# A change to a kernel

A Trainium2 kernel in raw Bass. Each change is traced through the code before it is run; then its result is given, and at the end why.

## The inputs

The reference program's inputs, by name, type and shape:

~~~text
x: float32 [625, 768]
src: int32 [20000]
dst: int32 [20000]
L0_gnn_W1s: float32 [768, 768]
L0_gnn_b1s: float32 [768]
L0_gnn_W1d: float32 [768, 768]
L0_gnn_b1d: float32 [768]
L0_gnn_attn1: float32 [8, 96]
L0_gnn_ln1_w: float32 [768]
L0_gnn_ln1_b: float32 [768]
L0_gnn_Wos: float32 [768, 768]
L0_gnn_bos: float32 [768]
L0_gnn_Wod: float32 [768, 768]
L0_gnn_bod: float32 [768]
L0_gnn_attno: float32 [1, 768]
L0_gnn_lno_w: float32 [768]
L0_gnn_lno_b: float32 [768]
L0_ffn_gate_w: float32 [768, 16]
L0_ffn_gate_b: float32 [16]
L0_ffn_fc1_w: float32 [16, 768, 1536]
L0_ffn_fc1_b: float32 [16, 1536]
L0_ffn_ln_w: float32 [16, 1536]
L0_ffn_ln_b: float32 [16, 1536]
L0_ffn_fc2_w: float32 [16, 1536, 768]
L0_ffn_fc2_b: float32 [16, 768]
~~~

## The kernel

This version passes the check below. Parts that the changes do not touch are left out, as marked.

~~~python
import concourse.bass as bass
from concourse import mybir
from contextlib import ExitStack, contextmanager
F32 = mybir.dt.float32
F16 = mybir.dt.float16
F32R = mybir.dt.float32r
I32 = mybir.dt.int32
ALU = mybir.AluOpType
ACT = mybir.ActivationFunctionType
AX = mybir.AxisListType
N, D, E_GNN = 625, 768, 20000
P, T = 125, 5
COLS = E_GNN // P
GROUPS = T * T
EB = 128
NQ, NQI = 256, 192
KD = D // 128
HALF = D // 2
SLOPE, EPS = 0.2, 1e-5
ABSENT = -1e30
G = 8
OCTETS = -(-((E_GNN + GROUPS * (EB - 1)) // EB) // G)
MIN_OCTETS = -(-(-(-E_GNN // EB)) // G)
INFLIGHT = 5
FOUR, BUFS = 4, 4
APART = ((0, 112), (112, P))
BESIDE, EVERY = 5, 5
LAST_COLUMN = (GROUPS - 1) * P + (GROUPS - 1) // 4 * 12
X, FF = 16, 1536
TOP = 3
KF = FF // 128
S = 128
SHARED = (N + S - 1) // S
MAXT = SHARED + (N * TOP + X * (S - 1)) // S
MINT = SHARED + (N * TOP + S - 1) // S
NTAB = MAXT + 1
@contextmanager
def stage(nc):
    used = []
    def sem(name):
        used.append(nc.alloc_semaphore(name))
        return used[-1]
    with ExitStack() as memory:
        yield memory, sem
        nc.clear_and_free_semaphores(used)
        nc.all_engine_barrier()
class Chain:
    def __init__(self, engine, sem):
        self.engine, self.sem, self.n = engine, sem, 0
    def __call__(self, ins):
        self.n += 1
        ins.then_inc(self.sem, 1)
        self.engine.wait_ge(self.sem, self.n)
def gnn_moe(nc, a, out):
    top = ExitStack()
    with top:
        def sb(name, shape, dt=F32, ctx=top):
            return ctx.enter_context(nc.sbuf_tensor(name, shape, dt))
        def dram(name, shape, dt=F32):
            return nc.dram_tensor(name, shape, dt, kind="Internal").ap()
        psum = top.enter_context(nc.psum_tensor("psum", [128, 8 * 512], F32))
# ... lines 62 to 66 left out
        before = sb("before", [P, P])
# ... lines 68 to 74 left out
def row_stats(nc, chain, src, width, stats, mv):
    parts = width // (384 if width == D else 512)
    step = width // parts
    for c in range(parts):
        last = nc.vector.bn_stats(stats[:, c, :], src[:, c * step:(c + 1) * step])
        if c < parts - 1:
            last.then_inc(chain.sem, 1)
            chain.n += 1
    chain(last)
    chain(nc.vector.bn_aggr(mv, stats[:, 0:parts, :].rearrange("p c s -> p (c s)")))
def graph_layers(nc, a, gnn, sb, dram, psum, bank, x_rows, ident, eps, before, ones):
    def gb(name, shape, dt=F32):
        return sb(name, shape, dt, gnn)
# ... lines 88 to 105 left out
    def inputs(k):
        p = ("W1s", "W1d", "b1s", "b1d", "attn1", "ln1_w", "ln1_b") if k == 0 else \
            ("Wos", "Wod", "bos", "bod", "attno", "lno_w", "lno_b")
        return [a["L0_gnn_" + n] for n in p]
# ... lines 110 to 112 left out
    def node_tiles(pe, q):
        word = pe.value_load(tile_words[0:1, bass.ds(q, 1)], min_val=0, max_val=36 * (64 ** 4 - 1) // 63)
        return [[((word >> (6 * u + 3 * side)) & 7).with_bounds(min_val=0, max_val=T - 1) for side in range(2)]
                for u in range(4)]
    def last_octet_of(eng):
        return eng.value_load(last_octet[0:1, 0:1], min_val=(MIN_OCTETS - 1) | 1, max_val=(OCTETS - 1) | 1)
# ... lines 119 to 122 left out
    for k in range(2):
        H = heads[k]
        HD = D // H
# ... lines 126 to 189 left out
        lin_row = sb(f"lin_row{k}", [128, H, N], F32, kept)
# ... lines 191 to 195 left out
        with stage(nc) as (project, sem):
# ... lines 197 to 218 left out
            def product(n):
                t, c = divmod(n, 2)
                return fs[:, t, :] if c == 0 else fd[:, t % 2, :]
            def half_bank(m):
                return bank[7] if k == 0 else bank[m % 4]
            ROOM = 1 if k == 0 else 4
            TAB_SET = 32 * (T + 1)
            def octets_after(m):
                return range(m * OCTETS // (2 * T), (m + 1) * OCTETS // (2 * T))
            def early_bank(m):
                return bank[(2, 3, 6, 7)[m % 4]]
# ... lines 230 to 304 left out
                def source_product(m):
                    t, h = divmod(m, 2)
                    pe.wait_ge(xT_ok, 2 * T)
                    pe.wait_ge(w_in[0], 16)
                    if m >= 4:
                        pe.wait_ge(early_copied, m - 3)
                    for kk in range(KD):
                        last = nc.tensor.matmul(early_bank(m)[0:P, 0:HALF], xT[:, kk, t * P:(t + 1) * P],
                                                weights[:, 0, kk, h * HALF:(h + 1) * HALF],
                                                start=(kk == 0), stop=(kk == KD - 1))
                    last.then_inc(early_ok, 1)
# ... lines 316 to 338 left out
            def order_act(act):
# ... lines 340 to 356 left out
                for n in range(2 * T):
                    act.wait_ge(turned, n + 1)
                    t, h = divmod(n, 2)
                    nc.scalar.copy(xT[:, 3 * h:3 * h + 3, t * P:(t + 1) * P],
                                   bank[6 + n % 2][:, 0:3 * P].rearrange("p (k n) -> p k n", k=3)).then_inc(xT_ok, 1)
                def copy_source(m):
                    t, h = divmod(m, 2)
                    act.wait_ge(early_ok, m + 1)
                    nc.scalar.copy(fs[0:P, t, h * HALF:(h + 1) * HALF], early_bank(m)[0:P, 0:HALF]).then_inc(early_copied, 1)
                for m in range(BESIDE - 1):
                    copy_source(m)
# ... lines 368 to 370 left out
                for i in range(COLS // FOUR):
# ... lines 372 to 376 left out
                    nc.scalar.activation(to_item[:, i % BUFS, 1, :], away_item[:, i % 2, :], ACT.Relu,
                                         scale=-1.0, bias=1.0).then_inc(item_hot_act, 1)
                    if i % EVERY == 1 and BESIDE - 1 + i // EVERY < 2 * T:
                        copy_source(BESIDE - 1 + i // EVERY)
                act.wait_ge(permuted, COLS // FOUR)
                for e in range(2):
                    nc.scalar.copy(col[:, e, 0:NQI], bank[e][:, 0:NQI]).then_inc(col_ok, 1)
                for e in range(2):
                    nc.scalar.copy(col16[:, e, :], bank[e][:, 0:NQI]).then_inc(col_ok, 1)
                act.wait_ge(row_turned, 1)
                nc.scalar.copy(row16[:].rearrange("q b e -> q (b e)"), bank[2][:]).then_inc(row_ok, 1)
            def order_dve(dve):
                link = Chain(dve, o_chain)
# ... lines 390 to 520 left out
                def tile_word():
                    link(nc.vector.scalar_tensor_tensor(out=item_tile[0:1, 0, :], in0=item_tile[0:1, 1, :], scalar=8.0,
                                                        in1=item_tile[0:1, 0, :], op0=ALU.mult, op1=ALU.add))
                    by_quad = item_tile[0:1, 0, :].rearrange("o (g u) -> o g u", u=4)
                    link(nc.vector.tensor_copy(words_f[:], by_quad[:, :, 0]))
                    for u in range(1, 4):
                        link(nc.vector.scalar_tensor_tensor(out=words_f[:], in0=by_quad[:, :, u], scalar=float(64 ** u),
                                                            in1=words_f[:], op0=ALU.mult, op1=ALU.add))
                    link(nc.vector.tensor_copy(tile_words[:], words_f[:]))
# ... lines 530 to 545 left out
            def hots(dve, o):
                if o >= 2:
                    dve.wait_ge(counted, o - 1)
                for e in range(2):
                    four = [EB, G // FOUR, P, FOUR]
                    last = nc.vector.tensor_tensor(hot[:, o % 2, e], iota_n.unsqueeze(1).to_broadcast(four),
                                                   col16[:, e, o * G:(o + 1) * G].rearrange("e (w u) -> e w u", u=FOUR)
                                                   .unsqueeze(2).to_broadcast(four), ALU.is_equal)
                last.then_inc(hot_ok, 1)
            def count(pe, o):
                words = [pe.value_load(column_words[0:1, 4 * o + v:4 * o + v + 1], min_val=0,
                                       max_val=LAST_COLUMN * 4097) for v in range(4)]
                pe.wait_ge(hot_ok, o + 1)
                for u in range(G):
                    word = words[u // 2]
                    at = ((word >> 12) if u % 2 else (word & 4095)).with_bounds(min_val=0, max_val=LAST_COLUMN)
                    last = nc.tensor.matmul(psum[0:P, bass.ds(at, P)], hot[:, o % 2, 1, u // FOUR, :, u % FOUR],
                                            hot[:, o % 2, 0, u // FOUR, :, u % FOUR],
                                            start=False, stop=False, skip_group_check=True)
                last.then_inc(counted, 1)
            with nc.Block() as block:
# ... lines 567 to 587 left out
                    def _(pool):
                        order_pool(pool)
                @block.scalar
                def _(act):
# ... lines 592 to 596 left out
                    if k == 1:
                        for n in range(2 * T):
                            act.wait_ge(turned, n + 1)
                            t, h = divmod(n, 2)
                            nc.scalar.copy(xT[:, 3 * h:3 * h + 3, t * P:(t + 1) * P],
                                           bank[4 + n % 4][:, 0:3 * P].rearrange("p (k n) -> p k n", k=3)
                                           ).then_inc(xT_ok, 1)
                    else:
                        act.wait_ge(tab_set, TAB_SET)
                    for n in range(2 * T):
                        t, c = divmod(n, 2)
                        if k == 1:
                            act.wait_ge(proj_read, 2 * (n + 1))
                        elif c == 0:
                            act.wait_ge(fs_ok, t + 1)
                        else:
                            act.wait_ge(proj_read, 2 * (t + 1))
                        nc.scalar.copy(parts[c][0][:, t, :], product(n)).then_inc(hi_ok, 1)
                    if k == 0:
                        act.wait_ge(counted, OCTETS)
                        for b in range(4):
                            nc.scalar.copy(flat[0:P, b * 500:(b + 1) * 500], bank[b][0:P, 0:500]).then_inc(copied, 1)
                        act.wait_ge(copied, 4)
                @block.tensor
                def _(pe):
                    if k == 0:
                        order_pe(pe)
                    for n in range(2 * T) if k == 1 else ():
                        t, h = divmod(n, 2)
                        if n >= 4:
                            pe.wait_ge(xT_ok, n - 3)
# ... lines 628 to 639 left out
                    for n in range(2 * T) if k == 1 else range(1, 2 * T, 2):
                        t, c = divmod(n, 2)
                        pe.wait_ge(xT_ok, 2 * t + 2)
                        pe.wait_ge(w_in[c], 16)
# ... lines 644 to 656 left out
                def _(dve):
# ... lines 658 to 668 left out
                    def low_part(n):
                        t, c = divmod(n, 2)
                        dve.wait_ge(hi_ok, n + 1)
                        nc.vector.tensor_tensor(parts[c][1][:, t, :], product(n), parts[c][0][:, t, :].bitcast(F32),
                                                ALU.subtract).then_inc(lo_ok, 1)
                    def linear_part(t):
                        link(nc.vector.tensor_tensor(prod[:], fs[:, t, :], attn_s[0:P, 0, :], ALU.mult))
                        nc.vector.tensor_reduce(lin[:, t, :], prod[:].rearrange("p (h d) -> p h d", h=H),
                                                AX.X, ALU.add).then_inc(lin_ok, 1)
                    for n in range(2 * T):
                        t, c = divmod(n, 2)
                        if k == 0 and c == 0:
                            dve.wait_ge(early_copied, 2 * t + 2)
                            nc.vector.tensor_tensor(fs[0:P, t, :], fs[0:P, t, :], vecs[0:P, 0, :], ALU.add).then_inc(fs_ok, 1)
# ... lines 683 to 688 left out
                        for h in range(2):
                            m = 2 * n + h if k == 1 else 2 * t + h
                            dve.wait_ge(proj_ok, m + 1)
                            if c == 1 and t >= 2 and h == 0:
                                dve.wait_ge(lo_ok, n - 3)
                                dve.wait_ge(hi_ok, n - 3)
                            nc.vector.tensor_tensor(product(n)[:, h * HALF:(h + 1) * HALF], half_bank(m)[0:P, 0:HALF],
                                                    vecs[0:P, c, h * HALF:(h + 1) * HALF], ALU.add).then_inc(proj_read, 1)
                            if h == 0 and n:
                                low_part(n - 1)
                            if h == 1 and c == 0:
                                dve.wait_ge(proj_read, m + 1)
                                if t:
# ... lines 702 to 708 left out
                    if k == 0:
                        dve.wait_ge(counted, OCTETS)
                        for b in range(4, 7):
                            width = min(500, T * N - b * 500)
                            link(nc.vector.tensor_copy(flat[0:P, b * 500:b * 500 + width], bank[b][0:P, 0:width]))
        with stage(nc) as (attend, sem):
            edges = ExitStack()
            pick = sb(f"pick{k}", [P, 4, 2, 2 * EB], F32R, edges)
            away = sb(f"away{k}", [P, 2, 4 * EB], F32, edges)
            rows = sb(f"rows{k}", [128, 4, 4 * EB], F16, edges)
            relu = sb(f"relu{k}", [EB, 4, 2 * D], F32, edges)
            logit = sb(f"logit{k}", [EB, G, H], F32, edges)
            idx = sb(f"idx{k}", [EB, G], I32, edges)
            row_in = [sem(f"row_in{k}{i}") for i in range(2)]
            go_act = sem(f"go_act{k}")
            (go, away_ok, pick_ok, z_ok, z_used, logit_ok, idx_ok) = (
                sem(f"{s}{k}") for s in ("go", "away_ok", "pick_ok", "z_ok", "z_used", "logit_ok", "idx_ok"))
            scattered = [sem(f"scattered{k}{u}") for u in range(G)]
            landed, lin_in = sem(f"landed{k}"), sem(f"lin_in{k}")
            A_PAIR = 1 if H > 1 else 2
            BY_ACT = 4 if H > 1 else 0
            if BY_ACT:
                act_sums = sem("act_sums")
            def edges_sp(sp):
                last = last_octet_of(sp)
                sp.sem_inc(landed, 1)
                for u in range(G):
                    sp.wait_ge(scattered[u], 16)
                    sp.sem_inc(landed, 1)
                for lo, hi in APART:
                    sp.dma_start(lin_row[lo:hi].rearrange("p h s -> p (h s)"),
                                 lin_tab[k].rearrange("h s -> (h s)").partition_broadcast(hi - lo)).then_inc(lin_in, 16)
                with sp.Fori(1, last + 1) as g:
                    for u in range(G):
                        sp.wait_ge(scattered[u], (g + 1) * 16)
                        sp.sem_inc(landed, 1)
                sp.wait_ge(lin_in, 32)
                sp.wait_ge(go_act, 2)
            def edges_pool(pool):
                def indices(half, g, again):
                    if again:
                        pool.wait_ge(landed, g * G + half * 4 - 3)
                    nc.gpsimd.tensor_copy(idx[:, half * 4:half * 4 + 4],
                                          slot_row[:, bass.ds(g * G + half * 4, 4)]).then_inc(idx_ok, 1)
                def scatter(u, g, done):
                    n = g * G + u
                    pool.wait_ge(idx_ok, g * 2 + u // 4 + 1)
                    if H > 1:
                        pool.wait_ge(logit_ok, g * 4 + u // 2 + 1)
                        if u % 2:
                            pool.wait_ge(act_sums, (g * 4 + u // 2 + 1) * BY_ACT)
                    else:
                        pool.wait_ge(z_used, n + 1)
                    pool.wait_ge(landed, done)
                    nc.gpsimd.sem_inc(go, 1)
                    nc.gpsimd.indirect_dma_start(
                        logit_tab[k], bass.IndirectOffsetOnAxis(ap=idx[:, u:u + 1], axis=0),
                        logit[:, u, :], None).then_inc(scattered[u], 16)
                last = last_octet_of(pool)
                indices(0, 0, False)
                indices(1, 0, False)
                for u in range(G):
                    scatter(u, 0, pool.value_load(landed_by[0:1, u:u + 1], min_val=1, max_val=G + 1))
                    if u == 6:
                        indices(0, 1, True)
                with pool.Fori(1, last + 1) as g:
                    word = pool.value_load(landed_words[0:1, bass.ds(g, 1)], min_val=0, max_val=8 ** G - 1)
                    for u in range(G):
                        since = ((word >> (3 * u)) & 7).with_bounds(min_val=0, max_val=7)
                        scatter(u, g, since + (g * G + u - 4))
                        if u == 2:
                            indices(1, g, True)
                        if u == 6:
                            indices(0, g + 1, True)
                pool.wait_ge(landed, last * G + G + 1)
                pool.sem_inc(go, 1)
            def edges_pe(pe):
                def sums(i, j, tiles, again):
                    pe.wait_ge(pick_ok, j + 1)
                    if again:
                        pe.wait_ge(z_used, (j - 1) * A_PAIR)
                    for v in range(2):
                        to = 3 * (i % 2) * 512 + v * D
                        for lo, hi in (((0, 512), (512, D)) if v == 0 else ((0, 256), (256, D))):
                            for side in range(2):
                                for half in range(2):
                                    last = nc.tensor.matmul(
                                        psum[0:EB, to + lo:to + hi], pick[:, i, v, side * EB:(side + 1) * EB],
                                        parts[side][half][:, bass.ds(tiles[2 * (i % 2) + v][side], 1), lo:hi]
                                        .rearrange("p o d -> p (o d)"),
                                        start=(side == 0 and half == 0), stop=(side == 1 and half == 1))
                    last.then_inc(z_ok, 1)
                last = last_octet_of(pe)
                def octet(g, again):
                    for i in range(4):
                        if i % 2 == 0:
                            tiles = node_tiles(pe, g * 2 + i // 2)
                        sums(i, g * 4 + i, tiles, again or i >= 2)
                octet(0, False)
                octet(1, True)
                with pe.Fori(1, (last >> 1) + 1) as h:
                    octet((h * 2).with_bounds(min_val=2, max_val=NQI // G - 2), True)
                    octet((h * 2 + 1).with_bounds(min_val=3, max_val=NQI // G - 1), True)
            def edges_act(act):
                def load_rows(i, j):
                    act.dma_start(rows[:, i:i + 2, :].rearrange("p i e -> p (i e)"),
                                  row_tab[bass.ds(j * 2, 4), :].rearrange("v e -> (v e)")
                                  .partition_broadcast(128)).then_inc(row_in[i // 2], 16)
                def late_sums(i, j):
                    act.wait_ge(logit_ok, j + 1)
                    for c in range(BY_ACT):
                        h = H - BY_ACT + c
                        at = D + h * HD
                        nc.scalar.activation(relu[:, i, at:at + HD], relu[:, i, at:at + HD], ACT.Copy,
                                             accum_out=logit[:, 2 * i + 1, h:h + 1]).then_inc(act_sums, 1)
                def picks(i, j, g, again):
                    act.wait_ge(row_in[i // 2], (g + 1) * 16)
                    nc.scalar.activation(away[:, i % 2, :], rows[0:P, i, :], ACT.Abs,
                                         bias=minus_node[:]).then_inc(away_ok, 1)
                    act.wait_ge(away_ok, j + 1)
                    if i % 2:
                        load_rows(i - 1, j + 3)
                    if again:
                        act.wait_ge(z_ok, j - 3)
                    nc.scalar.activation(pick[:, i].rearrange("p v e -> p (v e)"), away[:, i % 2, :], ACT.Relu,
                                         scale=-1.0, bias=1.0).then_inc(pick_ok, 1)
# ... lines 835 to 847 left out
                for i in range(2):
                    act.wait_ge(row_in[i], last * 16 + 32)
                    act.sem_inc(go_act, 1)
            def edges_dve(dve):
                def weigh(i, j, again):
                    dve.wait_ge(z_ok, j + 1)
                    if again:
                        dve.wait_ge(logit_ok, j - 3)
                        dve.wait_ge(act_sums, (j - 3) * BY_ACT)
                    nc.vector.scalar_tensor_tensor(
                        out=relu[:, i, :].rearrange("p (v d) -> p v d", v=2),
                        in0=psum[0:EB, 3 * (i % 2) * 512:3 * (i % 2) * 512 + 2 * D].rearrange("p (v d) -> p v d", v=2),
                        scalar=0.0, in1=attn_s[:, 1:2, :].to_broadcast([128, 2, D]),
                        op0=ALU.max, op1=ALU.mult).then_inc(z_used, 1)
                def head_sums(i, j, again):
                    dve.wait_ge(z_used, j + 1)
                    if again:
                        dve.wait_ge(landed, 2 * (j - 3) + 1)
                    here = 2 * H - BY_ACT
                    nc.vector.tensor_reduce(logit[:, 2 * i:2 * i + 2, :].rearrange("p v h -> p (v h)")[:, 0:here],
                                            relu[:, i, 0:here * HD].rearrange("p (h d) -> p h d", h=here),
                                            AX.X, ALU.add).then_inc(logit_ok, 1)
                def dots(i, j, again):
                    dve.wait_ge(z_ok, j + 1)
                    if again:
                        dve.wait_ge(z_used, 2 * (j - 3))
                    for v in range(2):
                        if again:
                            dve.wait_ge(landed, 2 * (j - 4) + v + 2)
                        at = 3 * (i % 2) * 512 + v * D
                        last = nc.vector.scalar_tensor_tensor(
                            out=relu[:, i, v * D:(v + 1) * D], in0=psum[0:EB, at:at + D], scalar=0.0,
                            in1=attn_s[:, 1, :], op0=ALU.max, op1=ALU.mult, accum_out=logit[:, 2 * i + v, :])
                        last.then_inc(z_used, 1)
# ... lines 882 to 887 left out
                    with dve.Fori(1, last + 1) as g:
                        for i in range(4):
                            weigh(i, g * 4 + i, True)
                            head_sums((i + 3) % 4, g * 4 + i - 1, True)
                    head_sums(3, last * 4 + 3, True)
                else:
                    for i in range(4):
                        dots(i, i, False)
                    with dve.Fori(1, last + 1) as g:
                        for i in range(4):
                            dots(i, g * 4 + i, True)
            edges.close()
            layer.close()
            HEADS, RING = T * H, max(2 * H, 4)
            LEAD, AHEAD = (4, 3) if H > 1 else (2, 1)
            pair = sb(f"pair{k}", [P, 2, N, H], F32, attend)
            prob = sb(f"prob{k}", [P, RING, N], F32, attend)
            probT = sb(f"probT{k}", [P, 2, T, P], F32, attend)
            least = sb(f"least{k}", [P, RING], F32, attend)
            den = sb(f"den{k}", [P, RING], F32, attend)
            rden = sb(f"rden{k}", [P, H], F32, attend)
            o = sb(f"o{k}", [P, 2, D], F32, attend)
            o_neg = sb(f"o_neg{k}", [P, 2, D], F32, attend)
            pair_in = [sem(f"pair_in{k}{u}") for u in range(2)]
            x_in_again, shifted, normed = sem(f"x_in_again{k}"), sem(f"shifted{k}"), sem(f"normed{k}")
            if k == 1:
                x_and_b = sb("x_and_b", [P, T, D], F32, attend)
            (sum_ok, exp_ok, prob_ok, turned, probT_ok, summed, achain, neg_ok, elu_ok, std_ok, mul_ok, var_ok,
             added, o_used) = (
                sem(f"{s}{k}") for s in ("sum_ok", "exp_ok", "prob_ok", "p_turned", "probT_ok", "summed", "achain",
                                         "neg_ok", "elu_ok", "std_ok", "mul_ok", "a_var_ok", "added", "o_used"))
            def attend_sp(sp):
                tab = logit_tab[k][0:N * N, :].rearrange("(t p s) h -> t p (s h)", t=T, p=P)
                for t in range(T):
                    if t >= 2:
                        sp.wait_ge(sum_ok, (t - 1) * H)
                    if t == 1:
                        sp.wait_ge(pair_in[0], 32)
                    for lo, hi in APART:
                        sp.dma_start(pair[lo:hi, t % 2].rearrange("p s h -> p (s h)"),
                                     tab[t, lo:hi, :]).then_inc(pair_in[t % 2], 16)
                if k == 1:
                    for lo, hi in APART:
                        sp.dma_start(x_and_b[lo:hi], a["x"].rearrange("(t p) d -> p t d", p=P)[lo:hi]
                                     ).then_inc(x_in_again, 16)
            def attend_pool(pool):
                for t in range(T):
                    pool.wait_ge(mul_ok, 2 * t + 2)
                    if t >= 2:
                        pool.wait_ge(o_used, t - 1)
                    nc.gpsimd.tensor_scalar(o_neg[:, t % 2, :], o[:, t % 2, :], 0.0, None, ALU.min).then_inc(neg_ok, 1)
                    if k == 0:
                        pool.wait_ge(elu_ok, t + 1)
                        nc.gpsimd.tensor_tensor(x_rows[:, t, :], x_rows[:, t, :], o_neg[:, t % 2, :],
                                                ALU.add).then_inc(added, 1)
            def attend_pe(pe):
                def turn(n):
                    b = 4 + 2 * (n % 2)
                    pe.wait_ge(prob_ok, n + 1)
                    if n >= 2:
                        pe.wait_ge(probT_ok, 2 * (n - 1))
                    for c in range(T):
                        to = bank[b][0:P, c * P:(c + 1) * P] if c < 4 else bank[b + 1][0:P, 0:P]
                        last = nc.tensor.transpose(to, prob[:, n % RING, c * P:(c + 1) * P], ident[0:P, 0:P])
                    last.then_inc(turned, 1)
                def weighted_sum(n):
                    t, h = divmod(n, H)
                    pe.wait_ge(probT_ok, 2 * (n + 1))
                    if t >= 2 and h == 0:
                        pe.wait_ge(mul_ok, 2 * (t - 1))
                    for lo, w in ([(h * HD, HD)] if H > 1 else [(0, HALF), (HALF, HALF)]):
                        for c in range(T):
                            last = nc.tensor.matmul(
                                bank[2 * (t % 2) + lo // HALF][0:P, lo % HALF:lo % HALF + w],
                                probT[:, n % 2, c, :], fs[:, c, lo:lo + w], start=(c == 0), stop=(c == T - 1))
                    last.then_inc(summed, 1)
                turn(0)
                for n in range(HEADS):
                    if n + 1 < HEADS:
                        turn(n + 1)
                    weighted_sum(n)
            def attend_act(act):
                def exps(n):
                    act.wait_ge(sum_ok, n + 1)
                    nc.scalar.activation(prob[:, n % RING, :], prob[:, n % RING, :], ACT.Exp, scale=-1.0,
                                         bias=least[:, n % RING:n % RING + 1]).then_inc(exp_ok, 1)
                def copy_turned(n):
                    act.wait_ge(turned, n + 1)
                    if n >= 2:
                        act.wait_ge(summed, n - 1)
                    b = 4 + 2 * (n % 2)
                    nc.scalar.copy(probT[:, n % 2, 0:4, :].rearrange("p c q -> p (c q)"),
                                   bank[b][0:P, 0:4 * P]).then_inc(probT_ok, 1)
                    nc.scalar.copy(probT[:, n % 2, 4, :], bank[b + 1][0:P, 0:P]).then_inc(probT_ok, 1)
                def elu(t):
                    act.wait_ge(neg_ok, t + 1)
                    nc.scalar.activation(o_neg[:, t % 2, :], o_neg[:, t % 2, :], ACT.Exp).then_inc(elu_ok, 1)
                for n in range(AHEAD):
                    exps(n)
                for n in range(HEADS):
                    t, h = divmod(n, H)
                    if n + AHEAD < HEADS:
                        exps(n + AHEAD)
                    copy_turned(n)
                    if H > 1 and t and h == 5:
                        elu(t - 1)
                    if H == 1 and t >= 2:
                        elu(t - 2)
                for t in range(T - 1 if H > 1 else T - 2, T):
                    elu(t)
                act.wait_ge(var_ok, 1)
                nc.scalar.activation(std[:], mv[:, :, 1], ACT.Sqrt, bias=eps[0:P, :]).then_inc(std_ok, 1)
            def attend_dve(dve):
                link = Chain(dve, achain)
                def sums(n):
                    t, h = divmod(n, H)
                    if h == 0:
                        dve.wait_ge(pair_in[t % 2], 32 * (t // 2 + 1))
                    if n >= RING:
                        dve.wait_ge(turned, n - RING + 1)
                    nc.vector.tensor_tensor_reduce(prob[:, n % RING, :], pair[:, t % 2, :, h], lin_row[0:P, h, :],
                                                   1.0, -2 * ABSENT, ALU.add, ALU.min,
                                                   least[:, n % RING:n % RING + 1]).then_inc(sum_ok, 1)
                def weigh(n):
                    dve.wait_ge(exp_ok, n + 1)
                    nc.vector.tensor_tensor_reduce(prob[:, n % RING, :], prob[:, n % RING, :], counts[0:P, n // H, :],
                                                   1.0, 0.0, ALU.mult, ALU.add,
                                                   den[:, n % RING:n % RING + 1]).then_inc(prob_ok, 1)
                def scale(t):
                    dve.wait_ge(prob_ok, (t + 1) * H)
                    at = t * H % RING
                    link(nc.vector.tensor_scalar(rden[:], den[:, at:at + H], 1e-30, None, ALU.max))
                    link(nc.vector.reciprocal(rden[:], rden[:]))
                    dve.wait_ge(summed, (t + 1) * H)
                    for c in range(2):
                        hh = max(H // 2, 1)
                        by = rden[:, (c * hh) % H:(c * hh) % H + hh]
                        nc.vector.tensor_tensor(
                            o[:, t % 2, c * HALF:(c + 1) * HALF].rearrange("p (h d) -> p h d", h=hh),
                            bank[2 * (t % 2) + c][0:P, 0:HALF].rearrange("p (h d) -> p h d", h=hh),
                            by.unsqueeze(2).to_broadcast([P, hh, HALF // hh]), ALU.mult).then_inc(mul_ok, 1)
                def finish(t):
# ... lines 1030 to 1039 left out
                    link(nc.vector.scalar_tensor_tensor(out=x_rows[:, t, :], in0=x_rows[:, t, :], scalar=mv[:, t, 0:1],
                                                        in1=vecs[0:P, 3, :], op0=ALU.subtract, op1=ALU.mult))
                for n in range(LEAD):
                    sums(n)
                for n in range(HEADS):
                    t, h = divmod(n, H)
                    if n + LEAD < HEADS:
                        sums(n + LEAD)
                    weigh(n)
                    if H > 1:
                        if t and h == 3:
                            scale(t - 1)
                        if t and h == 7:
                            finish(t - 1)
                    else:
# ... lines 1055 to 1081 left out
                def _(sp):
                    edges_sp(sp)
                    attend_sp(sp)
                @block.gpsimd
                def _(pool):
                    edges_pool(pool)
                    attend_pool(pool)
                @block.tensor
                def _(pe):
                    edges_pe(pe)
                    attend_pe(pe)
                @block.scalar
                def _(act):
                    edges_act(act)
                    attend_act(act)
                @block.vector
                def _(dve):
                    edges_dve(dve)
                    attend_dve(dve)
        kept.close()
def mixture(nc, a, out, moe, sb, dram, bank, x_space, x_rows, ident, eps, before, ones):
    def mb(name, shape, dt=F32):
        return sb(name, shape, dt, moe)
# ... lines 1105 to 1117 left out
    RAW = 3
    EARLY, LATE = range(RAW), range(RAW, KD)
# ... lines 1120 to 1132 left out
    def first_part(c):
        return nc.scalar.copy(w1_hi[:, c, :], w1_in_rows[:, c % RAW, :])
    def second_part(c):
        return nc.vector.tensor_tensor(w1_lo[:, c, :], w1_in_rows[:, c % RAW, :], w1_hi[:, c, :].bitcast(F32),
                                       ALU.subtract)
    with stage(nc) as (ff, sem):
        def fb(name, shape, dt=F32):
            return sb(name, shape, dt, ff)
# ... lines 1141 to 1198 left out
        row_in = [sem(f"row_in{u}") for u in range(2)]
        tokens_in, idx_ok, xg_in, y_out, go = (sem(s) for s in ("tokens_in", "idx_ok", "xg_in", "y_out", "e_go"))
        out_idx_in, y_ok = sem("out_idx_in"), sem("y_ok")
        w1_used, w2_used, x_turned, xgT_ok, h_turned, hT_ok = (
# ... lines 1203 to 1208 left out
        with nc.Block() as block:
            def final_tile(eng):
                return eng.value_load(last_tile[0:1, 0:1], min_val=MINT - 1 - SHARED, max_val=MAXT - 1 - SHARED) + SHARED
            def group_of(eng, j):
                return eng.value_load(tile_group[0:1, bass.ds(j, 1)], min_val=0, max_val=X)
            @block.sync
            def _(sp):
                def load_w1(e, g):
                    for c in range(KD):
                        sp.wait_ge(w1_ok, g * KD + c + 1 - RAW)
                        sp.sem_inc(go_sp, 1)
                        sp.dma_start(w1_in_rows[:, c % RAW, :], fc1_w[bass.ds(e, 1), c * 128:(c + 1) * 128, :]
                                     .rearrange("o p n -> (o p) n")).then_inc(w1_in[c], 16)
                def load_w2(e, before):
                    for c in range(KD):
                        sp.wait_ge(w2_used, before * KD + c + 1)
                        sp.sem_inc(go_sp, 1)
                        sp.dma_start(w2[:, 2 * c:2 * c + 2, :], fc2_w[bass.ds(e, 1), c * 256:(c + 1) * 256, :]
                                     .rearrange("o (k p) n -> (o p) k n", p=128)).then_inc(w2_in[c], 16)
                def row_of(table, g, top):
                    return sp.value_load(table[0:1, bass.ds(g, 1)], min_val=0, max_val=top)
                for c in EARLY:
                    sp.dma_start(w1_in_rows[:, c, :], fc1_w[0, c * 128:(c + 1) * 128, :]).then_inc(w1_in[c], 16)
# ... lines 1232 to 1282 left out
            def _(pool):
                def load_row(j, n, of, again):
                    e = 0 if isinstance(of, int) and of < SHARED else \
                        pool.value_load(tile_expert[0:1, bass.ds(of, 1)], min_val=0, max_val=X - 1)
                    if again:
                        pool.wait_ge(spread, 4 * j + n - 1)
                        pool.sem_inc(go, 1)
                    v = (fc1_b, ln_w, ln_b, fc2_b)[n]
                    nc.gpsimd.dma_start(row[:, n % 2, 0:v.shape[1]], v[bass.ds(e, 1), :]).then_inc(row_in[n % 2], 16)
                def spread_row(j, n, again):
                    if again:
                        used, times = ((biased, 3 * j), (centred, j), (hn_ok, j), (y_sb, 2 * (j - 1)))[n]
                        pool.wait_ge(used, times)
                    pool.wait_ge(row_in[n % 2], 16 * (2 * j + n // 2 + 1))
                    nc.gpsimd.sem_inc(go, 1)
                    width = (FF, FF, FF, D)[n]
                    nc.gpsimd.partition_broadcast(all_rows[:, n * FF:n * FF + width], row[:, n % 2, 0:width]).then_inc(spread, 1)
                def gather(j, again):
                    if again:
                        pool.wait_ge(x_turned, j - SHARED)
                    nc.gpsimd.tensor_copy(slot_idx[:], tokens[:, bass.ds(j - SHARED, 1), :]
                                          .rearrange("s o i -> s (o i)")).then_inc(idx_ok, 1)
                    pool.wait_ge(idx_ok, j - SHARED + 1)
                    nc.gpsimd.sem_inc(go, 1)
                    nc.gpsimd.indirect_dma_start(xg[:], None, token_rows,
                                                 bass.IndirectOffsetOnAxis(ap=slot_idx[:, 0:1], axis=0)).then_inc(xg_in, 16)
                def add_rows(j):
                    pool.wait_ge(y_ok, j + 1)
                    nc.gpsimd.sem_inc(go, 1)
                    nc.gpsimd.indirect_dma_start(out, bass.IndirectOffsetOnAxis(ap=out_idx[:, 0:1], axis=0),
                                                 y[:], None, bounds_check=N - 1, oob_is_err=False,
                                                 compute_op=ALU.add).then_inc(y_out, 16)
                def scatter_choices(ns):
                    for n in ns:
                        t, c = divmod(n, TOP)
                        if t:
                            pool.wait_ge(scattered[c], 16 * t)
                        at = c * T + t
                        nc.gpsimd.indirect_dma_start(
                            choice_token[c], bass.IndirectOffsetOnAxis(ap=slot_i[:, at:at + 1], axis=0),
                            choice[:, c, t, :], None).then_inc(scattered[c], 16)
                def tile(j, before, again, add=True):
# ... lines 1325 to 1332 left out
                    spread_row(j, 2, again)
                    if isinstance(j, int) and j + 1 == SHARED:
                        pool.wait_ge(tables_ok, 1)
                        pool.wait_ge(tokens_in, 16)
                        pool.wait_ge(token_out, 48)
                    load_row(j + 1, 0, j + 1, True)
                    if isinstance(j, int) and j + 1 == SHARED:
                        gather(j + 1, False)
                    spread_row(j, 3, again)
# ... lines 1342 to 1372 left out
                pool.wait_ge(row_in[1], 16 * (2 * (end + 1) + 1))
                pool.sem_inc(go, 1)
                load_row(end + 1, 3, end, False)
                pool.wait_ge(y_sb, 2 * end)
# ... lines 1377 to 1386 left out
                def turn_tokens(j, again):
                    pe.wait_ge(xg_in, 16 * (j - SHARED + 1))
                    for c in range(KD):
                        last = nc.tensor.transpose(bank[5 + c // 4][:, (c % 4) * S:(c % 4 + 1) * S],
                                                   xg[:, c * 128:(c + 1) * 128], ident[:])
                    last.then_inc(x_turned, 1)
# ... lines 1393 to 1405 left out
                def turn_hidden(j):
                    pe.wait_ge(hn_ok, j + 1)
                    pe.wait_ge(xgT_ok, 2 * (j + 2))
                    pe.wait_ge(xgT_lo_ok, 2 * (j + 2))
                    for b in range(3):
                        for u in range(4):
                            c = 4 * b + u
                            last = nc.tensor.transpose(bank[5 + b][:, u * S:(u + 1) * S],
                                                       h[:, c * 128:(c + 1) * 128], ident[:])
                        last.then_inc(h_turned, 1)
# ... lines 1416 to 1429 left out
                def turn_rows():
                    for n in range(2 * T):
                        t, half = divmod(n, 2)
                        pe.wait_ge(xf_ok, t + 1)
                        if n >= 4:
                            pe.wait_ge(xfT_ok, n - 3)
                        for u in range(3):
                            c = 3 * half + u
                            last = nc.tensor.transpose(bank[3 + n % 4][:, u * P:(u + 1) * P],
                                                       xf[:, t, c * 128:(c + 1) * 128], ident[0:P, 0:P])
                        last.then_inc(x_turned_ok, 1)
                def scores():
                    pe.wait_ge(g_in, 32)
                    for t in range(T):
                        pe.wait_ge(xfT_ok, 2 * t + 2)
                        for c in range(KD):
                            last = nc.tensor.matmul(bank[7][0:P, t * X:(t + 1) * X], xfT[:, c, t * P:(t + 1) * P],
                                                    gw[:, c, :], start=(c == 0), stop=(c == KD - 1))
                    last.then_inc(score_ok, 1)
                def positions():
                    pe.wait_ge(consts, 2)
                    pe.wait_ge(sel_ok, 1)
                    for t in range(T):
                        for c in range(t + 1):
                            nc.tensor.matmul(bank[3][0:P, HALF + t * X:HALF + (t + 1) * X],
                                             before16[:] if c == t else ones16[:],
                                             sel[:, c, :], start=(c == 0), stop=(c == t))
                    for c in range(T):
                        last = nc.tensor.matmul(bank[4][0:P, HALF:HALF + X], ones16[:], sel[:, c, :],
                                                start=(c == 0), stop=(c == T - 1))
                    last.then_inc(pos_ok, 1)
# ... lines 1461 to 1486 left out
            def _(act):
                def copy_tokens(j):
                    if isinstance(j, int) and j < SHARED:
                        if j:
                            act.wait_ge(w1_used, j * KD)
                        at = slice(j * S, min((j + 1) * S, N))
                        for lo, hi in ((0, 4), (4, KD)):
                            nc.scalar.copy(xgT_hi[:, lo:hi, 0:at.stop - at.start], xfT[:, lo:hi, at]).then_inc(xgT_ok, 1)
                        return
                    act.wait_ge(x_turned, j - SHARED + 1)
                    act.wait_ge(w1_used, j * KD)
                    nc.scalar.copy(xgT_hi[:, 0:4, :].rearrange("p k s -> p (k s)"), bank[5][:]).then_inc(xgT_ok, 1)
                    nc.scalar.copy(xgT_hi[:, 4:6, :].rearrange("p k s -> p (k s)"), bank[6][:, 0:2 * S]).then_inc(xgT_ok, 1)
                def first_parts(g, slices, tiles):
                    for c in slices:
                        act.wait_ge(w1_in[c], 16 * (g + 1))
                        act.wait_ge(w1_used, (tiles - 1) * KD + c + 1)
                        first_part(c).then_inc(w1_hi_ok, 1)
                def hidden(j):
                    for b in range(3):
                        act.wait_ge(biased, 3 * j + b + 1)
                        nc.scalar.activation(h[:, b * 512:(b + 1) * 512], h[:, b * 512:(b + 1) * 512],
                                             ACT.Gelu).then_inc(gelu_ok, 1)
                    act.wait_ge(aggr_ok, j + 1)
                    nc.scalar.activation(std[:], mv[:, 1:2], ACT.Sqrt, bias=eps[:]).then_inc(std_ok, 1)
                def copy_hidden(j, again):
                    for b in range(3):
                        act.wait_ge(h_turned, 3 * j + b + 1)
                        if again:
                            act.wait_ge(w2_used, j * KD)
                        nc.scalar.copy(hT[:, 4 * b:4 * b + 4, :].rearrange("p k s -> p (k s)"),
                                       bank[5 + b][:]).then_inc(hT_ok, 1)
                def load_out_slots(j, again):
                    if again:
                        act.wait_ge(y_out, 16 * j)
                    act.dma_start(out_idx[:], slot_token[bass.ds(j * S, S), :]).then_inc(out_idx_in, 16)
                def shared_parts(slices):
                    for c in slices:
                        act.wait_ge(w1_in[c], 16)
                        if c >= RAW:
                            act.wait_ge(w1_ok, c + 1 - RAW)
                        first_part(c).then_inc(w1_hi_ok, 1)
# ... lines 1529 to 1579 left out
                def second_parts(g, slices, tiles):
                    for c in slices:
                        dve.wait_ge(w1_hi_ok, g * KD + c + 1)
                        dve.wait_ge(w1_used, (tiles - 1) * KD + c + 1)
                        second_part(c).then_inc(w1_ok, 1)
# ... lines 1585 to 1627 left out
                def output(j, again, last=False):
                    dve.wait_ge(spread, 4 * (j + 1) + (1 if last else 4))
                    dve.wait_ge(w2_used, KD * (j + 1))
                    if again:
                        dve.wait_ge(y_out, 16 * j)
                    for b in range(2):
                        nc.vector.tensor_tensor(y[:, b * HALF:(b + 1) * HALF], bank[3 + b][:, 0:HALF],
                                                all_rows[:, 3 * FF + b * HALF:3 * FF + (b + 1) * HALF], ALU.add).then_inc(y_sb, 1)
                    dve.wait_ge(y_sb, 2 * (j + 1))
                    dve.wait_ge(out_idx_in, 16 * (j + 1))
                    nc.vector.tensor_scalar(y[:], y[:], out_idx[:, 1:2].bitcast(F32), None, ALU.mult).then_inc(y_ok, 1)
# ... lines 1639 to 1738 left out
                def merge():
                    dve.wait_ge(parts_in, 16 * TOP)
                    for c in range(1, TOP):
                        link(nc.vector.tensor_tensor(parts[:, 0], parts[:, 0], parts[:, c], ALU.add))
                    link(nc.vector.tensor_scalar(is_real[:], parts[:, 0, :, 1], 0.0, None, ALU.is_gt))
                    link(nc.vector.tensor_tensor(first_f[:], parts[:, 0, :, 0], spare_f[:], ALU.subtract))
                    link(nc.vector.tensor_tensor(first_f[:], first_f[:], is_real[:], ALU.mult))
                    link(nc.vector.tensor_tensor(first_f[:], first_f[:], spare_f[:], ALU.add))
                    link(nc.vector.tensor_copy(first_i[:, :, 1].bitcast(F32), parts[:, 0, :, 1]))
                    nc.vector.tensor_copy(first_i[:, :, 0], first_f[:]).then_inc(merged, 1)
# ... lines 1749 to 1768 left out
                def shared_parts(slices):
                    for c in slices:
                        dve.wait_ge(w1_hi_ok, c + 1)
                        second_part(c).then_inc(w1_ok, 1)
# ... lines 1773 to 1792 left out
def kernel(**inputs):
# ... lines 1794 to 1799 left out
    for name in inputs:
        v = _np.ascontiguousarray(inputs[name])
        arrays[f"in_{name}"] = v
        args[name] = nc.dram_tensor(f"in_{name}", v.shape, _mybir.dt.from_np(v.dtype), kind="ExternalInput").ap()
    out = nc.dram_tensor("out_0", (N, D), F32, kind="ExternalOutput").ap()
# ... lines 1805 to 1808 left out
~~~

## The check

Each version is built for the chip and then run in the instruction-level simulator with its race detector on. The run must end, and the outputs must be finite and agree with the reference within bounds. A version can fail by a data race, a semaphore race, a deadlock, NaN or inf, wrong values, a read of memory that it has not written, or a refusal by the build. The simulator fills memory that was never written with NaN and refuses most reads of bytes that still belong to an earlier tile. The race detector takes semaphore waits and drains, with what follows from them, as order. Queue order serves between TensorE's matmuls and transposes, except in the row-tile case below; on another engine it does not order a compute instruction's write after an earlier compute instruction's read, whatever the distance. It also counts as data races, when nothing orders them, two engines on one PSUM bank and 32-partition quadrant, reads included; two matmuls from different row tiles of one tiling mode into one bank and quadrant; and two Pool instructions in which different Q7 cores both read or both write the same 16 partitions, the cores being counted from each operand's start partition. A wait on an engine's compute instruction covers its earlier compute instructions. Most reads of SBUF or PSUM bytes last written under another tensor's name are refused, padding included.

## Change 1, to the kernel above

~~~diff
--- before.py
+++ after.py
@@ -903,6 +903,9 @@
             pair = sb(f"pair{k}", [P, 2, N, H], F32, attend)
             prob = sb(f"prob{k}", [P, RING, N], F32, attend)
             probT = sb(f"probT{k}", [P, 2, T, P], F32, attend)
+            if H > 1:
+                by_head = sb("by_head", [P, H, N], F32, attend)
+                apart = sem("apart")
             least = sb(f"least{k}", [P, RING], F32, attend)
             den = sb(f"den{k}", [P, RING], F32, attend)
             rden = sb(f"rden{k}", [P, H], F32, attend)
@@ -920,7 +923,7 @@
                 tab = logit_tab[k][0:N * N, :].rearrange("(t p s) h -> t p (s h)", t=T, p=P)
                 for t in range(T):
                     if t >= 2:
-                        sp.wait_ge(sum_ok, (t - 1) * H)
+                        sp.wait_ge(apart if H > 1 else sum_ok, (t - 1) * H)
                     if t == 1:
                         sp.wait_ge(pair_in[0], 32)
                     for lo, hi in APART:
@@ -967,6 +970,13 @@
                         turn(n + 1)
                     weighted_sum(n)
             def attend_act(act):
+                def take_apart(n):
+                    t, h = divmod(n, H)
+                    if h == 0:
+                        act.wait_ge(pair_in[t % 2], 32 * (t // 2 + 1))
+                    if t:
+                        act.wait_ge(sum_ok, n - H + 1)
+                    nc.scalar.copy(by_head[:, h, :], pair[:, t % 2, :, h]).then_inc(apart, 1)
                 def exps(n):
                     act.wait_ge(sum_ok, n + 1)
                     nc.scalar.activation(prob[:, n % RING, :], prob[:, n % RING, :], ACT.Exp, scale=-1.0,
@@ -982,10 +992,16 @@
                 def elu(t):
                     act.wait_ge(neg_ok, t + 1)
                     nc.scalar.activation(o_neg[:, t % 2, :], o_neg[:, t % 2, :], ACT.Exp).then_inc(elu_ok, 1)
+                FIRST = LEAD + 2
+                if H > 1:
+                    for n in range(FIRST):
+                        take_apart(n)
                 for n in range(AHEAD):
                     exps(n)
                 for n in range(HEADS):
                     t, h = divmod(n, H)
+                    if H > 1 and n + FIRST < HEADS:
+                        take_apart(n + FIRST)
                     if n + AHEAD < HEADS:
                         exps(n + AHEAD)
                     copy_turned(n)
@@ -1001,11 +1017,14 @@
                 link = Chain(dve, achain)
                 def sums(n):
                     t, h = divmod(n, H)
-                    if h == 0:
+                    if H > 1:
+                        dve.wait_ge(apart, n + 1)
+                    else:
                         dve.wait_ge(pair_in[t % 2], 32 * (t // 2 + 1))
                     if n >= RING:
                         dve.wait_ge(turned, n - RING + 1)
-                    nc.vector.tensor_tensor_reduce(prob[:, n % RING, :], pair[:, t % 2, :, h], lin_row[0:P, h, :],
+                    table = by_head[:, h, :] if H > 1 else pair[:, t % 2, :, h]
+                    nc.vector.tensor_tensor_reduce(prob[:, n % RING, :], table, lin_row[0:P, h, :],
                                                    1.0, -2 * ABSENT, ALU.add, ALU.min,
                                                    least[:, n % RING:n % RING + 1]).then_inc(sum_ok, 1)
                 def weigh(n):
~~~

### Trace

1. The diff, in order.
   - Hunk 1: for H > 1 it adds `by_head` [P, H, N] F32 in `attend` (SBUF, after `probT`) and the semaphore `apart`. Everything allocated later moves up.
   - Hunk 2: SP's reuse wait on `pair` for t >= 2 moves from `sum_ok` to `apart` when H > 1, count (t - 1) * H.
   - Hunk 3: new ACT function `take_apart(n)`, with waits on `pair_in` and `sum_ok`. It copies `pair[:, t % 2, :, h]` to `by_head[:, h, :]` and increments `apart`.
   - Hunk 4: `FIRST = LEAD + 2`, that many copies up front, then one per loop trip.
   - Hunk 5: for H > 1, DVE `sums(n)` waits on `apart` instead of `pair_in` and reads `by_head`.

2. Numbers. The tests on `h == 5` and `h == 7` and the constants of layer 0 fit H = 8 (the line with `heads` is left out). Then HEADS = 40, RING = 16, LEAD = 4, AHEAD = 3, FIRST = 6. For H = 1 all new expressions take the old branch, and `apart` is evaluated only under `H > 1`, so layer 1 is unchanged.

3. Space. `by_head` takes 8 * 625 * 4 = 20000 bytes per partition. The attend tensors were 40000 (`pair`) + 40000 (`prob`) + 5000 (`probT`) + about 12450 (`o`, `o_neg`, small ones), and become about 117.5 KB. Some base allocations are unseen, so the total cannot be formed. The printed indices suggest that the earlier project stage carried `weights` (73728), `parts` (61440), `xT` (15360) and `fd` (6144), about 156.7 KB over similar kept tensors. No refusal shows. One more semaphore, on about 40 in this stage, stays below the 256 on the core, of which some are reserved.

4. Operand legality. ACT reads SBUF fp32 at an element step of 8 on partitions 0 to 124 and writes unit-step fp32. Both patterns take partitions from dim 0. The DVE op has two SBUF inputs, `by_head` and `lin_row[0:P]`, both starting at partition 0. Legal. An fp32 Copy preserves the value.

5. Are the bytes of `by_head` free when ACT first writes them? `edges.close()` and `layer.close()` precede the allocation, while the edge phase runs in the same block, so `by_head` may lie over `relu`, `pick` or `parts`. `take_apart(0)` first does `act.wait_ge(pair_in[0], 32)`. SP issues those DMAs only after `sp.wait_ge(scattered[u], (g + 1) * 16)` for all eight u through the last octet, then `lin_in` 32 and `go_act` 2.
   - Each scatter follows `logit_ok` and, for odd u, `act_sums`. Those cover DVE's `tensor_reduce` and ACT's `late_sums` on `relu`.
   - `logit_ok` follows `z_used`, which follows `z_ok`, so PE's reads of `pick` and `parts` are finished.
   - `go_act` follows `row_in` at last * 16 + 32, so the extra row loads have landed.
   - Pool's extra `indices(0, g + 1, True)` comes before `scatter(7, ...)` in the queue, and a wait on `scattered[7]` covers Pool's earlier instructions.
   
   The start is ordered, and that also holds for the shifted `least`, `den`, `o` and `o_neg`. Part of `edges_act` is left out, and nothing printed there opens a gap.

6. Does DVE lose an order by dropping `pair_in`? `sums(0)` now does `dve.wait_ge(apart, 1)`. The increment comes from the ACT copy issued after `pair_in[0] >= 32`, so everything before SP's DMAs, the load of `lin_row` included, still precedes DVE's first write to `prob`. The order survives transitively.

7. Read after write on `by_head`. `sums(n)` waits for n + 1; copies are issued in order n = 0, 1, 2, ... and each adds 1. n = 0 needs 1, n = 17 needs 18, n = 39 needs 40. Total copies: 6 + 34 = 40. Each slice is fully written, 125 x 625, under its own name before it is read.

8. Write after read on `by_head`. `take_apart(8)` waits for `sum_ok >= 1`, which is `sums(0)`, the last reader of slice 0. `take_apart(20)` (t = 2, h = 4) needs 13, which is `sums(12)`, also slice 4. `take_apart(39)` needs 32, `sums(31)`, slice 7. ACT's write over its own older write is ordered by the same wait, since that `sums` waited on the older copy.

9. Reuse of `pair`. The only reader for H = 8 is now ACT. For t = 2 SP waits for `apart >= 8`: copies 0 to 7 of slot 0 done. t = 3 needs 16, t = 4 needs 24; each is exactly the end of the slot's former tile. Closed.

10. Can different increments meet a `pair_in` wait? The two DMAs of a tile give 32. Tile 2 adds to `pair_in[0]` only after SP saw 32 there, tile 3 to `pair_in[1]` only after `apart >= 16`, whose copies followed ACT's wait for `pair_in[1] >= 32`. Tile 4 follows `apart` 24, after ACT saw 64. Every wait asks for the full count with no later increment in flight. `apart` has one incrementing engine.

11. Deadlock at the start? ACT copies 0 to 5 with `pair_in[0]` only; DVE runs `sums` 0 to 3; ACT runs `exps` 0 to 2. ACT trip 0 does `take_apart(6)`, `exps(3)`, then `copy_turned(0)`, which needs `weigh(0)`. DVE trip 0 does `sums(4)` (needs `apart` 5, given) and `weigh(0)`. It moves.

12. Middle trips. ACT trip n needs `sum_ok >= n - 1` for `take_apart(n + 6)`; DVE issues `sums(n - 2)` at its trip n - 6. DVE trip n needs copy n + 4, issued at ACT trip n - 2, before `copy_turned(n)`. At n = 10, `take_apart(16)` needs tile 2, whose DMA needs copy 7, from ACT trip 1. At n = 18, tile 3 needs copy 15, from trip 9. At n = 26, tile 4 needs copy 23, from trip 17.

13. `scale` and `finish`. `scale(0)` at DVE trip 11 needs `summed` 8, hence `copy_turned(7)` on ACT. Before that stand `take_apart(13)` (`sum_ok` 6) and `exps(10)` (`sums(10)`, DVE trip 6). All earlier. `elu(0)` sits in ACT trip 13, after `take_apart(19)` (`sum_ok` 12), `exps(16)` (DVE trip 12) and `copy_turned(13)`; DVE asks for it in `finish(0)` at trip 15, by which time `weigh(13)` has been issued. `finish` is partly left out, but its place in the order is unchanged. At the tail, trips 34 to 39 add no copies. No cycle appears.

14. Weighing. No fault was found in ordering, counts, slots or operand shapes. The riskiest new access is ACT's first write to `by_head` over edge-phase bytes, closed by `act.wait_ge(pair_in[t % 2], 32 * (t // 2 + 1))` behind SP's waits on `scattered`. The residual doubt is the unseen allocation total and the unseen edge lines. The forecast is that the version passes.

Verdict before the run: it passes the check (chance of passing: 90 in 100).

### Result

The version failed with a data race.

~~~text
RaceCondition: Single-core race (core 0)
WRITE(by_head) without proper synchronization with prior op WRITE(idx0) which is Pool instruction #283, but this WRITE is only synchronized with Pool instructions through #278.
Prior Instruction I-4306 :  PL TensorCopy out=[dt.int32@idx0_set:[[8, 128], [1, 4]]] in=[dt.int32@slot_row_set:R[Pool_tmp_4309][[200, 128], [1, 4]]]  update:S[idx_ok0]++1
Current Instruction I-6764 : ACT TensorCopy out=[dt.float32@by_head_set+4375:[[5000, 125], [1, 625]]] in=[dt.float32@pair0_set+7:[[10000, 125], [8, 625]]]  update:S[apart]++1
~~~

## Trying a fix

ACT's write at by_head element 4375 = 7 * 625, `take_apart(7)`, hits bytes of idx0 that Pool TensorCopy #283 wrote. The [1, 4] output at column 0 fits `indices(0, g + 1, True)`; being unordered, it is likely the last trip's. `scatter(7, g, ...)` stands behind it in the queue, but waits only for idx_ok 2g + 2, which `indices(1, g, True)` completes. The copy gives increment 2g + 3, which nobody awaits. So step 5 errs: scattered[7] signals the DMA, not that copy. Adding `by_head` before `least` brought a write onto idx0. SP must await all copies: three for octet 0 and two per later octet, 2 * last + 3. Waiting before its pair DMAs orders every attend tensor, in both layers, whatever the offsets. No other printed copy lacks its wait.

~~~diff
--- before.py
+++ after.py
@@ -745,4 +745,5 @@
                 sp.wait_ge(lin_in, 32)
                 sp.wait_ge(go_act, 2)
+                sp.wait_ge(idx_ok, last * 2 + 3)
             def edges_pool(pool):
                 def indices(half, g, again):
~~~

SP now issues the pair DMAs after Pool's last index copy, and `pair_in` carries that order to ACT's first copy and, through `apart`, to DVE. The count equals all increments of idx_ok, so it can be reached and none comes later. Pool's copy needs only landed counts that SP gives before this wait, so no cycle arises. The remaining risk is another unordered edge access, in left-out ACT lines, under the longer attend layout; it weighs little. Chance of passing: 88 in 100.

The patched version passed the check.

The run confirms that the one wait in `edges_sp` is enough for the check; it was not run on a chip. The patch cures the fault and keeps all of change 1. SP's `pair` loads can no longer overlap the last index copy, in layer 1 too. "which nobody awaits" is false before the last trip: `scatter(0, g + 1, ...)` waits for idx_ok 2g + 3. No printed line shows another place to mend.

## Why change 1 failed

The deciding rule is read off the message, which does not state it: the completion of a DMA issued later from Pool's queue does not cover a Pool copy queued before it that Pool had neither waited for nor drained. The Trainium skill's GPSIMD page is related: queue order is no barrier between Q7 cores, and it asks for a wait on the producer's own semaphore. Before the change, likely layout alone protected these bytes. A late copy would corrupt `by_head`, but DMA latency lies between the two; harm on a chip is not run and unclear.

The trace in hindsight. Step 5 named `indices(0, g + 1, True)` and closed it falsely: "a wait on `scattered[7]` covers Pool's earlier instructions". It treated the completion of a DMA as that of a Pool compute instruction. Comparing the final count of `idx_ok` with the largest wait on it would have shown the gap.

Step 5 also never placed `idx`. If `pair` starts the attend space, `by_head` slice 7 covers about bytes 102500 to 105000, and the message puts `idx0` there. The old layer 0 attend tensors end at about 40000 + 40000 + 5000 + 64 + 64 + 32 + 6144 + 6144 = 97448. So in the passing kernel the same unwaited copy likely lay under no printed attend tensor.

Step 6 holds as written: what precedes SP's DMAs also precedes DVE's first write to `prob`, but the last index copy was not among it. Step 14 repeated the error of step 5 by calling ACT's first write "closed" behind SP's waits on `scattered`. In the patched version SP waits for the copy as well.

Step 3's 73728 bytes for `weights` is not supported either: two sides of 6 x 768 F32, as the printed indices suggest, give 36864, though the allocation is left out and the failure was not one of space. Its 15360 bytes for `xT` are off too: the printed indices suggest 6 x 625 F32, which is 15000. The counts in steps 7, 8 and 9 hold on recount.

To carry over. When a new or larger tensor reuses bytes of an earlier phase, find what orders each of that phase's last accesses to those bytes, above all a prefetching write that no one consumes. Compare the final count of its own semaphore with the largest wait on it; a wait on a later compute instruction of the same engine would serve the check as well. Completion of a DMA issued later from the Pool queue does not close such a write.
